# A change to a kernel

A Trainium2 kernel in raw Bass. Each change is traced through the code before it is run; then its result is given, and at the end why.

## The inputs

From the reference program:

~~~python
kernel_name = 'mk_seq_postln_d2_jaxref_r8_8be355'
~~~

The reference program's inputs, by name, type and shape:

~~~text
L0_attn_x: float32 [16, 256, 128]
L0_attn_Wqkv: float32 [128, 384]
L0_attn_Wo: float32 [128, 128]
L0_attn_bo: float32 [128]
L0_ffn_router_weight: float32 [128, 8]
L0_ffn_gate_up_proj: float32 [8, 128, 256]
L0_ffn_gate_up_proj_bias: float32 [8, 256]
L0_ffn_down_proj: float32 [8, 128, 128]
L0_ffn_down_proj_bias: float32 [8, 128]
L1_attn_Wq: float32 [256, 128]
L1_attn_Wk: float32 [256, 128]
L1_attn_Wv: float32 [128, 128]
L1_attn_Wo: float32 [128, 128]
L1_ffn_gate_w: float32 [8, 128]
L1_ffn_ln_gamma: float32 [128]
L1_ffn_ln_beta: float32 [128]
L1_ffn_fc1s: float32 [8, 512, 128]
L1_ffn_b1s: float32 [8, 512]
L1_ffn_fc2s: float32 [8, 128, 512]
L1_ffn_b2s: float32 [8, 128]
~~~

## The kernel

This version passes the check below. Parts that the changes do not touch are left out, as marked.

~~~python
from contextlib import ExitStack
from math import exp
import concourse.bass as bass
from concourse import mybir
F32 = mybir.dt.float32
BF16 = mybir.dt.bfloat16
ALU = mybir.AluOpType
ACT = mybir.ActivationFunctionType
I32 = mybir.dt.int32
U16 = mybir.dt.uint16
AX_X = mybir.AxisListType.X
P = 128
NB, T, C = 16, 256, 128
NTOK = NB * T
NTILE = NTOK // P
H, HD = 16, 8
HV = HD + 1
# ... lines 18 to 21 left out
NCH = NTOK // CH
# ... lines 23 to 96 left out
def project_layer0(nc, io, scratch, stacks, v_all, wo, bo, xn, consts):
    with ExitStack() as ctx:
        def sb(name, shape, dt=F32):
            return ctx.enter_context(nc.sbuf_tensor(name, shape, dt))
        def ps(name, shape, dt=F32):
            return ctx.enter_context(nc.psum_tensor(name, shape, dt))
        phase = consts["semaphores"]
        def sem(name):
            return phase.take(name)
# ... lines 106 to 142 left out
        half_of = [slice(2 * BUFS * i, 2 * BUFS * (i + 1)) for i in range(2)]
# ... lines 144 to 147 left out
        with nc.Block() as block:
# ... lines 149 to 194 left out
            def _(ve):
# ... lines 196 to 200 left out
                def item(c, j):
# ... lines 202 to 211 left out
                    nc.vector.tensor_tensor(roped[:, j, :], term[:, j, 0, :], term[:, j, 1, :], ALU.add).then_inc(s_rope, 1)
# ... lines 213 to 287 left out
def expert_layer0(nc, xn, stats, norm, norm_out, consts):
    ident = consts["ident"]
    with ExitStack() as ctx:
        def sb(name, shape, dt=F32):
            return ctx.enter_context(nc.sbuf_tensor(f"m0_{name}", shape, dt))
        def ps(name, shape, dt=F32):
            return ctx.enter_context(nc.psum_tensor(f"m0_{name}", shape, dt))
        phase = consts["semaphores"]
        def sem(name):
            return phase.take(f"m0_{name}")
# ... lines 298 to 305 left out
        shift = sb("shift", [P, NTILE])
# ... lines 307 to 323 left out
        s_sh = sem("shift_ready")
        s_inv = sem("spread_inverted")
# ... lines 326 to 348 left out
        groups = ((0, 2), (2, NCH))
# ... lines 350 to 352 left out
        with nc.Block() as block:
            @block.tensor
            def _(pe):
# ... lines 356 to 380 left out
                def turn_weights(c):
                    pe.wait_ge(s_wt, 1 if c < groups[0][1] else 2)
# ... lines 383 to 391 left out
                def add_bias(c):
                    pe.wait_ge(s_wT, c + 1)
                    for t in range(4):
                        here = slice(t * P, (t + 1) * P)
# ... lines 396 to 405 left out
                def reduce(n):
# ... lines 407 to 411 left out
                    for t in range(4):
                        here = slice(t * P, (t + 1) * P)
# ... lines 414 to 441 left out
            def _(ve):
                done, biased = [0], [0]
                def step(ins):
                    done[0] += 1
                    ins.then_inc(s_rt, 1)
                    ve.wait_ge(s_rt, done[0])
                def normalise(c):
                    for t in range(4 * c, 4 * c + 2):
                        nc.vector.tensor_scalar(xn[:, t, :], xn[:, t, :], stats[:, t, 0:1], norm.rstd[:, t:t + 1],
# ... lines 451 to 458 left out
                def tiles_of(group):
                    return slice(4 * groups[group][0], 4 * groups[group][1])
                def pick_first(group):
                    h = tiles_of(group)
                    order = desc[:, :].rearrange("p (o e) -> p o e", o=1).to_broadcast([P, h.stop - h.start, E])
                    m1, k1 = rs[0], rs[1]
                    ve.wait_ge(s_lk, groups[group][1])
                    step(nc.vector.reduce_max(m1[:, h, :], lg[:, h, :], AX_X))
                    step(nc.vector.tensor_tensor(ra[0][:, h, :], lg[:, h, :], wide(m1, h), ALU.is_ge))
                    step(nc.vector.tensor_tensor(ra[0][:, h, :], ra[0][:, h, :], order, ALU.mult))
                    step(nc.vector.reduce_max(k1[:, h, :], ra[0][:, h, :], AX_X))
                    step(nc.vector.tensor_tensor(ra[1][:, h, :], ra[0][:, h, :], wide(k1, h), ALU.is_equal))
                def pick_second(group):
                    h = tiles_of(group)
                    order = desc[:, :].rearrange("p (o e) -> p o e", o=1).to_broadcast([P, h.stop - h.start, E])
                    m1, m2, k2, d = rs[0], rs[2], rs[3], rs[4]
                    step(nc.vector.scalar_tensor_tensor(ra[2][:, h, :], ra[1][:, h, :], -BIG, lg[:, h, :], ALU.mult, ALU.add))
                    step(nc.vector.reduce_max(m2[:, h, :], ra[2][:, h, :], AX_X))
                    nc.vector.tensor_tensor(d[:, h, :], m2[:, h, :], m1[:, h, :], ALU.subtract).then_inc(s_ro, 1)
                    step(nc.vector.tensor_tensor(ra[3][:, h, :], ra[2][:, h, :], wide(m2, h), ALU.is_ge))
                    step(nc.vector.tensor_tensor(ra[3][:, h, :], ra[3][:, h, :], order, ALU.mult))
                    step(nc.vector.reduce_max(k2[:, h, :], ra[3][:, h, :], AX_X))
                    step(nc.vector.tensor_tensor(ra[4][:, h, :], ra[3][:, h, :], wide(k2, h), ALU.is_equal))
                def weigh_picks(group):
                    h = tiles_of(group)
                    d, p1, p2 = rs[4], rs[5], rs[6]
                    ve.wait_ge(s_ra, group + 1)
                    nc.vector.tensor_scalar(p1[:, h, :], d[:, h, :], -0.5, 0.5, ALU.mult, ALU.add).then_inc(s_rt, 1)
                    done[0] += 1
                    step(nc.vector.tensor_scalar(p2[:, h, :], d[:, h, :], 0.5, 0.5, ALU.mult, ALU.add))
                    nc.vector.tensor_tensor(ra[5][:, h, :], ra[1][:, h, :], wide(p1, h), ALU.mult).then_inc(s_rt, 1)
                    done[0] += 1
                    step(nc.vector.tensor_tensor(ra[4][:, h, :], ra[4][:, h, :], wide(p2, h), ALU.mult))
                    ve.wait_ge(s_wz, 1)
                    nc.vector.tensor_tensor(wt[:, h, 0:E], ra[5][:, h, :], ra[4][:, h, :], ALU.add).then_inc(s_wt, 1)
# ... lines 494 to 504 left out
                def accumulate(n):
                    c, e = n // E, n % E
                    ve.wait_ge(s_dn, n + 1)
                    ve.wait_ge(s_wt, 1 if c < groups[0][1] else 2)
                    after(ve, s_acc, n)
                    after(ve, s_y, biased[0])
                    for t in range(4):
                        y = xn[:, 4 * c + t, :]
                        last = nc.vector.scalar_tensor_tensor(y, ps_n[n % 2][:, t * P:(t + 1) * P], wt[:, 4 * c + t, e:e + 1], y,
                                                              ALU.mult, ALU.add)
                    last.then_inc(s_acc, 1)
                def add_bias(c, added):
                    ve.wait_ge(s_bm, c + 1)
                    ve.wait_ge(s_acc, added)
                    nc.vector.tensor_tensor(xn[:, 4 * c:4 * c + 4, :], ps_bias[c % 2][:, :].rearrange("p (t c) -> p t c", t=4),
                                            xn[:, 4 * c:4 * c + 4, :], ALU.add).then_inc(s_y, 1)
# ... lines 521 to 530 left out
                def make_shift(h):
                    nc.vector.scalar_tensor_tensor(shift[:, h], stats[:, h, 0], -1.0, norm.rstd[:, h], ALU.mult, ALU.mult).then_inc(s_sh, 1)
                normalise(0)
                make_shift(slice(0, norm.early))
                normalise(1)
                nc.vector.tensor_scalar(bup[:, :], bgu[:, :, 1], 1.0, None, ALU.add).then_inc(s_bup, 1)
# ... lines 537 to 553 left out
                for n in range(3, units):
# ... lines 555 to 559 left out
                    if n == 3:
                        accumulate(0)
                        norm.invert_rest(ve, s_inv)
                        make_shift(slice(norm.early, NTILE))
# ... lines 564 to 586 left out
            def _(act_e):
                def normalise(c):
                    t = 4 * c + 2
                    act_e.wait_ge(s_sh, 1 if t < norm.early else 2)
                    nc.scalar.activation(xn[:, t, :], xn[:, t, :], ACT.Identity, scale=norm.rstd[:, t:t + 1],
                                         bias=shift[:, t:t + 1]).then_inc(s_x1a, 1)
# ... lines 593 to 600 left out
                def runner_up(group):
                    h = slice(4 * groups[group][0], 4 * groups[group][1])
                    act_e.wait_ge(s_ro, group + 1)
# ... lines 604 to 650 left out
            def _(pool):
                for c in range(NCH):
                    t = 4 * c + 3
                    after(pool, s_inv, 12 if t >= norm.early else 0)
                    nc.gpsimd.tensor_scalar(xn[:, t, :], xn[:, t, :], stats[:, t, 0:1], norm.rstd[:, t:t + 1],
# ... lines 656 to 675 left out
def project_layer1(nc, stacks, scratch, v_all, xn, stats, norm, consts):
    ident = consts["ident"]
    with ExitStack() as ctx:
        def sb(name, shape, dt=F32):
            return ctx.enter_context(nc.sbuf_tensor(f"p1_{name}", shape, dt))
        def ps(name, shape, dt=F32):
            return ctx.enter_context(nc.psum_tensor(f"p1_{name}", shape, dt))
        phase = consts["semaphores"]
        def sem(name):
            return phase.take(f"p1_{name}")
# ... lines 686 to 693 left out
        s_inv = sem("spread_inverted")
# ... lines 695 to 709 left out
        with nc.Block() as block:
# ... lines 711 to 728 left out
            def _(pe):
                def turn(c):
# ... lines 731 to 736 left out
                turn(0)
                for c in range(NCH):
                    if c + 1 < NCH:
                        turn(c + 1)
# ... lines 741 to 750 left out
            def _(ve):
                def normalise(c):
                    for t in range(4 * c, 4 * c + 3):
                        nc.vector.tensor_scalar(xn[:, t, :], xn[:, t, :], stats[:, t, 0:1], norm.rstd[:, t:t + 1],
# ... lines 755 to 762 left out
                norm.invert_rest(ve, s_inv)
# ... lines 764 to 800 left out
            def _(pool):
                def normalise(c):
                    t = 4 * c + 3
                    after(pool, s_inv, 12 if t >= norm.early else 0)
                    nc.gpsimd.tensor_scalar(xn[:, t, :], xn[:, t, :], stats[:, t, 0:1], norm.rstd[:, t:t + 1],
# ... lines 806 to 819 left out
def invert_seed(nc, ve, sem, var, x, t, out):
    nc.vector.tensor_scalar(x, var, EPS, None, ALU.add).then_inc(sem, 1)
    ve.wait_ge(sem, 1)
    nc.vector.tensor_scalar(t.bitcast(I32), x.bitcast(I32), 1, None, ALU.logical_shift_right).then_inc(sem, 1)
    ve.wait_ge(sem, 2)
    nc.vector.tensor_scalar(out.bitcast(I32), t.bitcast(I32), -1.0, float(RSQRT_SEED), ALU.mult, ALU.add).then_inc(sem, 1)
    ve.wait_ge(sem, 3)
def invert_refine(nc, ve, sem, x, t, out, turn):
    n = 3 * turn + 3
    nc.vector.tensor_tensor(t, out, out, ALU.mult).then_inc(sem, 1)
    ve.wait_ge(sem, n + 1)
    nc.vector.scalar_tensor_tensor(t, t, -0.5, x, ALU.mult, ALU.mult).then_inc(sem, 1)
    ve.wait_ge(sem, n + 2)
    nc.vector.scalar_tensor_tensor(out, t, 1.5, out, ALU.add, ALU.mult).then_inc(sem, 1)
    ve.wait_ge(sem, n + 3)
def invert_root(nc, ve, sem, var, x, t, out):
    invert_seed(nc, ve, sem, var, x, t, out)
    for turn in range(3):
        invert_refine(nc, ve, sem, x, t, out, turn)
def finish_layer1(nc, io, xn, stats, norm, consts):
# ... lines 840 to 842 left out
    NT = NTILE
    sum_d = nc.dram_tensor("sum", [NTOK, C], F32, kind="Internal").ap()
    rows_d = nc.dram_tensor("normed", [NTOK, ROW], F32, kind="Internal").ap()
    with ExitStack() as ctx:
        def sb(name, shape, dt=F32):
            return ctx.enter_context(nc.sbuf_tensor(f"c_{name}", shape, dt))
        def ps(name, shape):
            return ctx.enter_context(nc.psum_tensor(f"c_{name}", shape, F32))
        phase = consts["semaphores"]
        def sem(name):
            return phase.take(f"c_{name}")
# ... lines 854 to 862 left out
        side = sb("side", [P, T], BF16)
        count, parted = sb("count", [P, 4], BF16), sb("parted", [P, 2], BF16)
        level, base = sb("level", [P, 4]), sb("base", [P, 4])
        flag = sb("flag", [P, 3])
        reached, thr, need, before_sel = [sb(n, [P, 1]) for n in ("reached", "thr", "need", "before_sel")]
        before = sb("before", [P, 2])
        ones = sb("ones", [P, T])
        more, equal, order, sel, rank, place = [sb(n, [P, T]) for n in ("more", "equal", "order", "sel", "rank", "place")]
        passed = sb("passed", [P, 2, CAP], BF16)
        whole, part = sb("whole", [P, T], I32), sb("part", [P, T], I32)
        low, high = sb("low", [P, T], BF16), sb("high", [P, T], BF16)
        hot_a = sb("hot_a", [P, NT, SLOTA, E], BF16)
        hot_b = sb("hot_b", [P, SLOTB, T], BF16)
        owned = sb("owned", [P, SLOTB, E])
        rows = sb("rows", [P, SLOTB], BF16)
        y = sb("y", [P, YBUFS, 4, ROW])
        kept = sb("kept", [P, 2, 4, 1])
        yT = sb("yT", [P, 2, CAP])
        hT = sb("hT", [P, 2, 4, CAP])
        ob = sb("ob", [P, 2, 4, C])
        o = sb("o", [P, 2, 4, C])
        primer = sb("primer", [P, 1])
        bns = sb("bns", [P, NT, 6])
        ostats = sb("ostats", [P, NT, 2])
        vx, vt, rstd, shift = [sb(n, [P, NT]) for n in ("vx", "vt", "rstd", "shift")]
        ps_x = [ps(f"ps_x{i}", [P, CH]) for i in range(2)]
        ps_s = ps("ps_s", [P, CH])
        ps_c = ps("ps_c", [P, CH])
        ps_t = ps("ps_t", [P, CH])
        ps_l = ps("ps_l", [P, CH])
        ps_i = ps("ps_i", [P, CH])
        ps_y, ps_h, ps_o = ps_x[0], (ps_x[1], ps_s), (ps_t, ps_l)
        found = (ps_l, ps_c)
        s_x3 = sem("tile_normalised")
        s_x3p = sem("tile_normalised_by_pool")
        s_rest = sem("spread_inverted")
        s_xp = sem("x_transposed")
        s_xT = sem("x_rows_copied")
        s_sc = sem("scores_ready")
        s_th = sem("tanh_done")
        s_score = sem("score_ready")
        s_stp = sem("score_transposed")
        s_scol = sem("score_columns_kept")
        s_v3 = sem("variance_scaled")
        s_yr = sem("row_scale_step")
        s_two = sem("x3_doubled")
        s_yn = sem("rows_normalised_by_act")
        s_ynp = sem("rows_normalised_by_pool")
        s_w = [sem(f"expert_weights_loaded{i}") for i in range(2)]
        s_d = sem("rows_stored")
        s_sd = sem("sums_stored")
        s_st = sem("vector_step")
        s_level = sem("levels_ready")
        s_cnt = sem("rows_counted")
        s_side = sem("sides_summed")
        s_tot = sem("tokens_counted")
        s_part = sem("flags_counted")
        s_pre = sem("prefixes_ready")
        s_place = sem("places_ready")
        s_ptp = sem("places_transposed")
        s_pass = sem("tiles_passed_ready")
        s_hot = sem("onehots_ready")
        s_l = sem("rows_found")
        s_rows = sem("rows_kept")
        s_ix = sem("indices_found")
        s_end = sem("indices_kept")
        s_y = [sem(f"rows_gathered{i}") for i in range(YBUFS)]
        s_yp = sem("rows_transposed")
        s_yT = sem("rows_scaled")
        s_kp = sem("row_weights_kept")
        s_h = sem("hidden_ready")
        s_g = sem("gelu_done")
        s_o = sem("output_ready")
        s_ow = sem("output_weighted")
        s_ob = sem("bias_added")
        s_sum = sem("rows_added")
        s_in = [sem(f"sum_loaded{i}") for i in range(4)]
        s_bn = sem("row_stats_taken")
        s_ag = sem("row_stats_merged")
        s_inv = [sem(f"spread_inverted{i}") for i in range(2)]
        s_sh = sem("shift_ready")
        s_n = sem("output_normalised")
        s_na = sem("output_normalised_by_act")
        s_np = sem("output_normalised_by_pool")
        s_out = sem("output_stored")
        quarter = NT // 4
        groups = ((0, 2), (2, 4))
        src, dst = [d.rearrange("(t p) c -> p t c", p=P) for d in (sum_d, io["out"])]
        def tiles(engine, i):
            first = quarter * i + sum(OUT_SPLIT[i][:engine])
            return range(first, first + OUT_SPLIT[i][engine])
        def so_far(engine, i):
            return sum(OUT_SPLIT[k][engine] for k in range(i + 1))
        with nc.Block() as block:
            @block.sync
            def _(sp):
                for e in range(2):
                    sp.dma_start(w[:, e, :], io["w1"][e, :, :]).then_inc(s_w[e], 16)
                sp.wait_ge(s_yn, NT // 2)
                sp.wait_ge(s_ynp, NT // 2)
                sp.wait_ge(s_scol, 2)
                sp.dma_start(rows_d.rearrange("(t p) c -> p t c", p=P), yn[:, :, :]).then_inc(s_d, 16)
                sp.wait_ge(s_two, 8)
                sp.dma_start(sum_d.rearrange("(t p) c -> p t c", p=P), twice[:, :, :]).then_inc(s_sd, 16)
                for e in range(2, E):
                    sp.wait_ge(s_ob, e - 1)
                    sp.dma_start(w[:, e % 2, :], io["w1"][e, :, :]).then_inc(s_w[e % 2], 16)
                sp.wait_ge(s_sum, 64 * E)
                for i in range(4):
                    here = slice(quarter * i, quarter * (i + 1))
                    sp.dma_start(xn[:, here, :], src[:, here, :]).then_inc(s_in[i], 16)
                for i in range(4):
                    here = slice(quarter * i, quarter * (i + 1))
                    after(sp, s_n, so_far(0, i))
                    sp.wait_ge(s_na, so_far(1, i))
                    sp.wait_ge(s_np, so_far(2, i))
                    sp.dma_start(dst[:, here, :], xn[:, here, :]).then_inc(s_out, 16)
                sp.wait_ge(s_out, 64)
            @block.tensor
            def _(pe):
                def turn(c):
                    pe.wait_ge(s_x3, 3 * c + 3)
                    pe.wait_ge(s_x3p, c + 1)
                    after(pe, s_xT, c - 1)
                    for t in range(4):
                        last = nc.tensor.transpose(ps_x[c % 2][:, t * P:(t + 1) * P], xn[:, 4 * c + t, :], ident[:, :])
                    last.then_inc(s_xp, 1)
                def weigh(c):
                    pe.wait_ge(s_xT, c + 1)
                    for i in range(2):
                        j, g = (2 * c + i) // 4, (2 * c + i) % 4
                        last = nc.tensor.matmul(ps_s[32 * g:32 * g + 32, 0:T], wgp[:, j, :], x3T[:, c % 2, T * i:T * i + T],
                                                start=j == 0, stop=j == 3, skip_group_check=True)
                    last.then_inc(s_sc, 1)
                turn(0)
                for c in range(1, NCH):
                    turn(c)
                    weigh(c - 1)
                weigh(NCH - 1)
                pe.wait_ge(s_score, 1)
                for half in range(2):
                    last = nc.tensor.transpose(ps_t[:, half * P:half * P + P], score[:, half * P:half * P + P], ident[:, :])
                last.then_inc(s_stp, 1)
                for r in range(ROUNDS):
                    n = 3 if r + 1 < ROUNDS else 2
                    pe.wait_ge(s_cnt, 2 * r + 2)
                    pe.wait_ge(s_side, min(r + 1, ROUNDS - 1))
                    nc.tensor.matmul(ps_c[:, 0:n], same[:, :].bitcast(BF16), count[:, 0:n], start=True, stop=True).then_inc(s_tot, 1)
                pe.wait_ge(s_part, 2)
                nc.tensor.matmul(ps_c[:, 4:6], lower[:, :].bitcast(BF16), parted[:, :], start=True, stop=True)
                nc.tensor.matmul(ps_c[:, 8:9], same[:, :].bitcast(BF16), parted[:, 0:1], start=True, stop=True).then_inc(s_pre, 1)
                pe.wait_ge(s_place, 1)
                pe.wait_ge(s_scol, 2)
                for half in range(2):
                    last = nc.tensor.transpose(ps_t[:, T + half * P:T + half * P + P], place[:, half * P:half * P + P], ident[:, :])
                last.then_inc(s_ptp, 1)
                pe.wait_ge(s_pass, 2)
                for k in range(4):
                    for half in range(2):
                        nc.tensor.matmul(ps_i[:, E * k:E * k + E], passed[:, half, k * P:k * P + P], tilew[:, :].bitcast(BF16),
                                         start=k == 0 and half == 0, stop=False, skip_group_check=True)
                for half, (b0, b1) in enumerate(HOT_PARTS):
                    pe.wait_ge(s_hot, SLOTA + b1)
                    for t in range(NT):
                        here = slice(E * t, E * t + E)
# ... lines 1028 to 1069 left out
            def _(ve):
                v, done = nc.vector, [0]
                def step(ins):
                    done[0] += 1
                    ins.then_inc(s_st, 1)
                    ve.wait_ge(s_st, done[0])
                v.tensor_copy(level[:, :], table[:, 0:4]).then_inc(s_level, 1)
                for c in range(NCH):
                    if c == 4:
                        norm.invert_rest(ve, s_rest)
                    for t in range(4 * c, 4 * c + 3):
                        v.tensor_scalar(xn[:, t, :], xn[:, t, :], stats[:, t, 0:1], norm.rstd[:, t:t + 1],
                                        ALU.subtract, ALU.mult).then_inc(s_x3, 1)
                step(v.tensor_tensor(var3[:, :], norm.rstd[:, :], norm.rstd[:, :], ALU.mult))
                v.tensor_tensor(var3[:, :], var3[:, :], stats[:, :, 1], ALU.mult).then_inc(s_v3, 1)
                ve.wait_ge(s_v3, 1)
                invert_root(nc, ve, s_yr, var3[:, :], yx[:, :], yt[:, :], yr[:, :])
                step(v.memset(ones[:, :], 1.0))
                ve.wait_ge(s_th, 1)
                v.tensor_scalar(score[:, :], tanh[:, :], 1.0, 0.5, ALU.add, ALU.mult).then_inc(s_score, 1)
                ve.wait_ge(s_score, 1)
                for r in range(ROUNDS):
                    steps = table[:, 8 * r + 4:8 * r + 8]
                    ve.wait_ge(s_level, r + 1)
                    for j in range(2):
                        v.tensor_scalar(hit[:, j, :], score[:, :], level[:, j:j + 1], 0.0, ALU.is_ge, ALU.add,
                                        accum_out=count[:, j:j + 1]).then_inc(s_cnt, 1)
                    if r + 2 < ROUNDS:
                        v.scalar_tensor_tensor(base[:, :], sides[:, 0:4], level[:, 3:4], table[:, 8 * r + 8:8 * r + 12], ALU.mult, ALU.add)\
# ... lines 1099 to 1101 left out
                    if r + 1 < ROUNDS:
                        step(v.scalar_tensor_tensor(flag[:, :], ps_c[:, 0:3], 0.0, sides[:, 4:7], ALU.add, ALU.is_ge, accum_out=reached[:, :]))
                    if r + 2 < ROUNDS:
                        v.scalar_tensor_tensor(level[:, :], steps, reached[:, 0:1], base[:, :], ALU.mult, ALU.add).then_inc(s_level, 1)
                    elif r + 2 == ROUNDS:
                        step(v.scalar_tensor_tensor(thr[:, :], steps[:, 0:1], reached[:, 0:1], level[:, 3:4], ALU.mult, ALU.add))
                        v.tensor_scalar(level[:, 0:2], table[:, 8 * r + 8:8 * r + 10], thr[:, 0:1], None, ALU.add).then_inc(s_level, 1)
                    else:
                        step(v.tensor_scalar(flag[:, 0:2], ps_c[:, 0:2], CAP - 0.5, None, ALU.is_ge))
                        v.scalar_tensor_tensor(thr[:, :], steps[:, 0:1], flag[:, 0:1], thr[:, :], ALU.mult, ALU.add).then_inc(s_st, 1)
                        done[0] += 1
                        step(v.tensor_tensor(level[:, 2:3], level[:, 1:2], flag[:, 1:2], ALU.mult))
                        step(v.tensor_tensor(thr[:, :], thr[:, :], level[:, 2:3], ALU.max))
                v.tensor_scalar(more[:, :], score[:, :], thr[:, 0:1], 0.0, ALU.is_gt, ALU.add, accum_out=parted[:, 0:1]).then_inc(s_part, 1)
                v.tensor_scalar(equal[:, :], score[:, :], thr[:, 0:1], 0.0, ALU.is_equal, ALU.add, accum_out=parted[:, 1:2]).then_inc(s_part, 1)
                ve.wait_ge(s_part, 2)
                ve.wait_ge(s_pre, 1)
                v.tensor_scalar(need[:, :], ps_c[:, 8:9], -1.0, float(CAP), ALU.mult, ALU.add).then_inc(s_st, 1)
                done[0] += 1
                step(v.tensor_copy(before[:, :], ps_c[:, 4:6]))
                v.scalar_tensor_tensor(before_sel[:, :], before[:, 1:2], need[:, 0:1], before[:, 0:1], ALU.min, ALU.add).then_inc(s_st, 1)
                done[0] += 1
                step(v.tensor_tensor_scan(order[:, :], ones[:, :], equal[:, :], before[:, 1:2], ALU.mult, ALU.add))
                step(v.scalar_tensor_tensor(sel[:, :], order[:, :], need[:, 0:1], equal[:, :], ALU.is_le, ALU.mult))
                step(v.tensor_tensor(sel[:, :], sel[:, :], more[:, :], ALU.add))
                step(v.tensor_tensor_scan(rank[:, :], ones[:, :], sel[:, :], before_sel[:, 0:1], ALU.mult, ALU.add))
                v.scalar_tensor_tensor(place[:, :], rank[:, :], -(NTOK + 1.0), sel[:, :], ALU.add, ALU.mult).then_inc(s_place, 1)
                for half in range(2):
                    v.tensor_scalar(passed[:, half, :], slot[:, :], rank[:, half * P + P - 1:half * P + P], None, ALU.is_ge).then_inc(s_pass, 1)
                ve.wait_ge(s_ptp, 1)
                step(v.tensor_scalar(whole[:, :], ps_t[:, T:2 * T], float(NTOK), None, ALU.add))
                step(v.tensor_scalar(part[:, :], whole[:, :], SLOTB - 1, None, ALU.bitwise_and))
                v.tensor_tensor(high[:, :], whole[:, :], part[:, :], ALU.subtract).then_inc(s_st, 1)
                done[0] += 1
                step(v.tensor_copy(low[:, :], part[:, :]))
                for i in range(SLOTA):
                    v.tensor_scalar(hot_a[:, :, i, :], high[:, :].rearrange("p (t e) -> p t e", e=E), float(SLOTB * i), row[:, 0:1], ALU.is_equal, ALU.mult).then_inc(s_hot, 1)
                for i in range(SLOTB):
                    v.tensor_scalar(hot_b[:, i, :], low[:, :], float(i), None, ALU.is_equal).then_inc(s_hot, 1)
                for half, (b0, b1) in enumerate(HOT_PARTS):
                    here = slice(b0, b1)
                    ve.wait_ge(s_l, half + 1)
                    step(v.tensor_tensor(owned[:, here, :], found[half][:, 0:E * (b1 - b0)].rearrange("p (b e) -> p b e", e=E), own[:, here, :], ALU.mult))
                    with nc.allow_low_precision("rows are whole numbers up to 127"):
                        v.reduce_sum(rows[:, here], owned[:, here, :], AX_X).then_inc(s_rows, 1)
                ve.wait_ge(s_ix, 1)
                v.tensor_copy(idx[:, :, :], ps_i[:, 0:4 * E].rearrange("p (k e) -> p k e", k=4)).then_inc(s_end, 1)
                def scale(e):
                    u = e % 2
                    ve.wait_ge(s_yp, e + 1)
                    after(ve, s_ow, e - 1)
                    nc.vector.tensor_copy(kept[:, u, :, :], y[:, e % YBUFS, :, C + e:C + e + 1]).then_inc(s_kp, 1)
                    after(ve, s_h, 4 * (e - 1))
                    nc.vector.tensor_scalar(yT[:, u, :], ps_y[:, :], gb[:, 0:1], gb[:, 1:2], ALU.mult, ALU.add).then_inc(s_yT, 1)
                def finish(e):
                    u = e % 2
                    ve.wait_ge(s_o, e + 1)
                    after(ve, s_ow, e - 1)
                    nc.vector.tensor_tensor(ob[:, u, :, :], ps_o[u][:, :].rearrange("p (a c) -> p a c", a=4),
                                            w[:, u:u + 1, 2 * F + 4:W1].to_broadcast([P, 4, C]), ALU.add).then_inc(s_ob, 1)
                    ve.wait_ge(s_ob, e + 1)
                    ve.wait_ge(s_kp, e + 1)
                    after(ve, s_sum, 64 * (e - 1))
                    nc.vector.tensor_tensor(o[:, u, :, :], ob[:, u, :, :],
                                            kept[:, u, :, :].to_broadcast([P, 4, C]), ALU.mult).then_inc(s_ow, 1)
                scale(0)
                for e in range(E):
                    if e + 1 < E:
                        scale(e + 1)
                    finish(e)
                def take_stats(i):
                    ve.wait_ge(s_in[i], 16)
                    for t in range(quarter * i, quarter * (i + 1)):
                        nc.vector.bn_stats(bns[:, t, :], xn[:, t, :]).then_inc(s_bn, 1)
                def merge(i):
                    ve.wait_ge(s_bn, quarter * (i + 1))
                    for t in range(quarter * i, quarter * (i + 1)):
                        nc.vector.bn_aggr(ostats[:, t, :], bns[:, t, :]).then_inc(s_ag, 1)
# ... lines 1180 to 1186 stand in the diff
                        take_stats(i)
                        merge(i)
                    invert(group)
                for i in range(4):
                    for t in tiles(0, i):
                        nc.vector.tensor_scalar(xn[:, t, :], xn[:, t, :], ostats[:, t, 0:1], rstd[:, t:t + 1],
                                                ALU.subtract, ALU.mult).then_inc(s_n, 1)
            @block.scalar
            def _(act):
                for c in range(NCH):
                    act.wait_ge(s_xp, c + 1)
                    after(act, s_sc, c - 1)
                    nc.scalar.activation(x3T[:, c % 2, :], ps_x[c % 2][:, :], ACT.Copy).then_inc(s_xT, 1)
                act.wait_ge(s_sc, NCH)
                nc.scalar.activation(tanh[:, :], ps_s[:, 0:T], ACT.Tanh).then_inc(s_th, 1)
                act.wait_ge(s_stp, 1)
                for h in range(2):
                    nc.scalar.activation(yn[:, h:NT:2, C:ROW].rearrange("p (j g) e -> p g j e", g=4),
                                         ps_t[:, h * P:h * P + P].rearrange("p (g j e) -> p g j e", g=4, e=E), ACT.Copy).then_inc(s_scol, 1)
                act.wait_ge(s_score, 1)
                def sum_sides(r):
                    act.wait_ge(s_level, r + 1)
                    with nc.allow_low_precision("sums of signs are whole numbers up to 256"):
                        nc.scalar.activation(side[:, :], score[:, :], ACT.Sign, bias=level[:, 2:3], accum_out=count[:, 2:3])\
                            .then_inc(s_side, 1)
                act.wait_ge(s_x3, 3 * NCH)
                act.wait_ge(s_x3p, NCH)
                for r in range(ROUNDS - 1):
                    sum_sides(r)
                    if r == 0:
                        act.wait_ge(s_yr, 12)
                    if r < 8:
                        for t in (4 * r, 4 * r + 2):
                            nc.scalar.activation(yn[:, t, 0:C], xn[:, t, :], ACT.Copy, scale=yr[:, t:t + 1]).then_inc(s_yn, 1)
                    else:
                        for t in (8 * r - 64, 8 * r - 60):
                            nc.scalar.activation(twice[:, t:t + 4, :], xn[:, t:t + 4, :], ACT.Copy, scale=2.0).then_inc(s_two, 1)
                nc.scalar.activation(primer[:, :], yr[:, 0:1], ACT.Gelu_apprx_tanh)
                for e in range(E):
                    after(act, s_o, e - 1)
                    act.wait_ge(s_w[e % 2], 16 * (e // 2) + 16)
                    for f in range(4):
                        act.wait_ge(s_h, 4 * e + f + 1)
                        nc.scalar.activation(hT[:, e % 2, f, :], ps_h[f % 2][:, :], ACT.Gelu_apprx_tanh,
                                             bias=w[:, e % 2, 2 * F + f:2 * F + f + 1]).then_inc(s_g, 1)
                for i in range(4):
                    act.wait_ge(s_sh, 1 if i < groups[0][1] else 2)
                    for t in tiles(1, i):
                        nc.scalar.activation(xn[:, t, :], xn[:, t, :], ACT.Identity, scale=rstd[:, t:t + 1],
                                             bias=shift[:, t:t + 1]).then_inc(s_na, 1)
            @block.gpsimd
            def _(pool):
                for c in range(NCH):
                    t = 4 * c + 3
                    after(pool, s_rest, 12 if t >= norm.early else 0)
                    nc.gpsimd.tensor_scalar(xn[:, t, :], xn[:, t, :], stats[:, t, 0:1], norm.rstd[:, t:t + 1],
                                            ALU.subtract, ALU.mult).then_inc(s_x3p, 1)
                pool.wait_ge(s_yr, 12)
                pool.wait_ge(s_x3, 3 * NCH)
                pool.wait_ge(s_x3p, NCH)
                for t in range(1, NT, 2):
                    nc.gpsimd.tensor_scalar(yn[:, t, 0:C], xn[:, t, :], yr[:, t:t + 1], None, ALU.mult).then_inc(s_ynp, 1)
                def gather(e, parts=range(4)):
                    after(pool, s_yp, e - YBUFS + 1)
                    after(pool, s_kp, e - YBUFS + 1)
                    for a in parts:
                        nc.gpsimd.indirect_dma_start(out=y[:, e % YBUFS, a, :], out_offset=None, in_=rows_d,
                                                     in_offset=bass.IndirectOffsetOnAxis(ap=idx[:, a, e:e + 1], axis=0))\
                            .then_inc(s_y[e % YBUFS], 16)
                def scatter(e):
                    pool.wait_ge(s_ow, e + 1)
                    after(pool, s_sum, 64 * e)
                    for a in range(4):
                        nc.gpsimd.indirect_dma_start(out=sum_d,
                                                     out_offset=bass.IndirectOffsetOnAxis(ap=idx[:, a, e:e + 1], axis=0),
                                                     in_=o[:, e % 2, a, :], in_offset=None, compute_op=ALU.add)\
                            .then_inc(s_sum, 16)
                pool.wait_ge(s_d, 16)
                pool.wait_ge(s_end, 1)
                for e in range(YBUFS + 1):
                    gather(e)
                pool.wait_ge(s_sd, 16)
                scatter(0)
                gather(4)
                scatter(1)
                gather(5)
                scatter(2)
                gather(6)
                scatter(3)
                gather(7, (0, 1))
                scatter(4)
# ... lines 1278 to 1283 stand in the diff
                    for t in tiles(2, i):
                        nc.gpsimd.tensor_scalar(xn[:, t, :], xn[:, t, :], ostats[:, t, 0:1], rstd[:, t:t + 1],
                                                ALU.subtract, ALU.mult).then_inc(s_np, 1)
class Norm:
    def __init__(self, nc, ctx, name, stats, phase, early):
        self.nc, self.stats, self.early = nc, stats, early
        self.ve = ctx.enter_context(nc.sbuf_tensor(f"{name}_ve", [P, NTILE], F32))
        self.t = ctx.enter_context(nc.sbuf_tensor(f"{name}_t", [P, NTILE], F32))
        self.rstd = ctx.enter_context(nc.sbuf_tensor(f"{name}_rstd", [P, NTILE], F32))
        self.s_ag = phase.take(f"{name}_row_stats_merged")
        self.s_r = phase.take(f"{name}_rstd")
    def merge(self, bns, t):
        self.nc.vector.bn_aggr(self.stats[:, t, :], bns[:, t, :]).then_inc(self.s_ag, 1)
    def seed_early(self, ve):
        h = slice(0, self.early)
        ve.wait_ge(self.s_ag, self.early)
        invert_seed(self.nc, ve, self.s_r, self.stats[:, h, 1], self.ve[:, h], self.t[:, h], self.rstd[:, h])
    def refine_early(self, ve, turn):
        h = slice(0, self.early)
        invert_refine(self.nc, ve, self.s_r, self.ve[:, h], self.t[:, h], self.rstd[:, h], turn)
    def invert_rest(self, ve, sem):
        h = slice(self.early, NTILE)
        invert_root(self.nc, ve, sem, self.stats[:, h, 1], self.ve[:, h], self.t[:, h], self.rstd[:, h])
def attend_softmax(nc, io, stacks, scratch, v_all, xn, norm, consts, wo, bo):
    fill_rows, score_rows, max_row = 6 * HD + QROWS, SROWS, 6 * HD + QROWS
    scale = HD ** -0.5
    ident, ident_bf, tri4 = consts["ident"], consts["ident_bf"], consts["tri4"]
    qst, kst = stacks
    with ExitStack() as ctx:
        def sb(name, shape, dt=F32):
            return ctx.enter_context(nc.sbuf_tensor(f"a0_{name}", shape, dt))
        def ps(name, shape, dt=F32):
            return ctx.enter_context(nc.psum_tensor(f"a0_{name}", shape, dt))
        phase = consts["semaphores"]
        def sem(name):
            return phase.take(f"a0_{name}")
        v_now = sb("v_now", [P, 2, 2, H, VW])
        prob = sb("prob", [P, 6, 1024])
        mx = sb("mx", [P, 2, 2, 4, 2])
        mres = sb("mres", [P, 2, 2, 8])
        mparts = sb("mparts", [P, 2, 2, 3, 8], BF16)
        mT = sb("mT", [48, 2, P], BF16)
        outT = sb("outT", [P, 2, T])
        rden = sb("rden", [P, 2, UH, 1])
        att = sb("att", [P, 2, H, HD])
        attT = sb("attT", [P, 2, P])
        bns = sb("bns", [P, NTILE, 6])
        pair = [ps(f"ps_pair{i}", [P, 1024]) for i in range(3)]
        ps_x = ps("ps_x", [P, 512])
        ps_y = ps("ps_y", [P, 512])
        s_st = [sem(f"stack_loaded{i}") for i in range(BUFS // 2)]
        s_mrow = [sem(f"max_rows_loaded{i}") for i in range(2)]
        s_af = sem("max_scores_ready")
        s_mx = sem("max_taken")
        s_mh = sem("max_hi_done")
        s_mr = sem("max_residual_done")
        s_mm = sem("max_mid_done")
        s_mp = sem("max_parts_done")
        s_mT = sem("max_transposed")
        s_mTc = sem("max_rows_copied")
        s_b = sem("scores_ready")
        s_e = sem("exp_done")
        s_k = sem("causal_masked")
        s_pv = sem("weighted_v_done")
        s_vz = sem("v_now_cleared")
        s_vn = sem("v_now_ready")
        s_ev = sem("out_rows_copied")
        s_tp = sem("out_transposed")
        s_xn = sem("x_loaded")
        s_bias = sem("bias_added")
        s_later = sem("later_weights_loaded")
        s_rd = sem("denominator_inverted")
        s_on = sem("out_normalised")
        s_aT = sem("attention_transposed")
        s_aTc = sem("attention_rows_copied")
        s_o = sem("output_projected")
        s_y = sem("residual_added")
        s_bn = sem("row_stats_taken")
        def head(u, m, i):
            return UH * (u % 2) + 2 * i + m
        def rows(m, n):
            return slice(64 * m, 64 * m + n)
        def bank(p, m):
            return pair[p][:, 512 * m:512 * m + 512]
        with nc.Block() as block:
            @block.sync
            def _(sp):
# ... lines 1371 to 1376 left out
                def load_x(i):
                    part = slice(NTILE // 4 * i, NTILE // 4 * (i + 1))
# ... lines 1379 to 1381 left out
                for u in range(1 - LEAD, NU):
# ... lines 1383 to 1392 left out
                    if u >= 2 and u % 2 == 0:
                        for name, dst in later[u - 2:u]:
                            sp.dma_start(dst[tuple(slice(None) for _ in dst.shape)], io[name]).then_inc(s_later, 16)
# ... lines 1396 to 1398 left out
            def _(pe):
# ... lines 1400 to 1451 left out
                def shade(f):
                    p, n, k0 = (1, 0, 2)[f], (2, 2, 4)[f], (P, P, 0)[f]
                    for m in range(2):
                        for b in range(4):
                            here = slice(32 * b, 32 * b + 32)
# ... lines 1457 to 1460 left out
                def weighted(n):
# ... lines 1462 to 1467 left out
                    for m in range(2):
                        for i in range(4):
                            part = slice(VW * i, VW * i + VW)
# ... lines 1471 to 1473 left out
                    for m in range(2):
                        for i in range(4):
                            part = slice(VW * i, VW * i + VW)
# ... lines 1477 to 1536 left out
            def _(ve):
# ... lines 1538 to 1559 left out
                def add_residual(b):
# ... lines 1561 to 1563 left out
                    nc.vector.tensor_tensor(y, ps_x[:, 0:2 * P].rearrange("p (t c) -> p t c", t=2), y, ALU.add).then_inc(s_y, 1)
# ... lines 1565 to 1572 left out
                for u in range(-LEAD, NU + 2):
# ... lines 1574 to 1585 left out
                    if u == NU:
                        norm.seed_early(ve)
                        for turn in range(3):
                            norm.refine_early(ve, turn)
# ... lines 1590 to 1624 left out
            def _(pool):
# ... lines 1626 to 1647 left out
                def take_v(b):
# ... lines 1649 to 1651 left out
                    for m in range(2):
                        ins = nc.gpsimd.tensor_copy(dst[:, :, 48 * m:48 * m + HV], src[:, :, m, :])
                    ins.then_inc(s_vn, 1)
                def add_bias(b):
                    if b % 4 == 0:
                        pool.wait_ge(s_xn, 4 * b + 16)
                    nc.gpsimd.tensor_tensor(xn[:, 2 * b:2 * b + 2, :], xn[:, 2 * b:2 * b + 2, :],
                                            bo[:, :, :].to_broadcast([P, 2, C]), ALU.add).then_inc(s_bias, 1)
# ... lines 1660 to 1674 left out
def attend_taylor(nc, stacks, scratch, v_all, xn, norm, consts, wo):
# ... lines 1676 to 1679 left out
    with ExitStack() as ctx:
        def sb(name, shape, dt=F32):
            return ctx.enter_context(nc.sbuf_tensor(f"a1_{name}", shape, dt))
        def ps(name, shape, dt=F32):
            return ctx.enter_context(nc.psum_tensor(f"a1_{name}", shape, dt))
        phase = consts["semaphores"]
        def sem(name):
            return phase.take(f"a1_{name}")
# ... lines 1688 to 1724 left out
        with nc.Block() as block:
# ... lines 1726 to 1815 left out
            def _(ve):
                nc.vector.memset(v_now[:, :, :, :, :], 0.0).then_inc(s_vz, 1)
                for q in range(2):
                    nc.vector.tensor_scalar(seen_n[:, q, :, 0], consts["later"]["row"][:, :], q * P + 1.0, 2.0 * DEN_EPS, ALU.add, ALU.add)\
# ... lines 1820 to 1829 left out
                def normalise(u):
# ... lines 1831 to 1833 left out
                    nc.vector.tensor_tensor(den[:, :, :, :], src[:, :, :, HD:HV], seen_n[:, :, :, :].to_broadcast([P, 2, UH, 1]), ALU.add).then_inc(s_de, 1)
                    ve.wait_ge(s_pre, u // 2 + 1)
                    nc.vector.tensor_tensor(num[:, :, :, :], src[:, :, :, 0:HD], pre[:, (u // 2) % 2, :, h0:h0 + UH, :], ALU.add).then_inc(s_num, 1)
# ... lines 1837 to 1845 left out
                def add_residual(b):
                    ve.wait_ge(s_o, b + 1)
                    y = xn[:, 2 * b:2 * b + 2, :]
                    nc.vector.tensor_tensor(y, ps_z[:, 0:2 * P].rearrange("p (t c) -> p t c", t=2), y, ALU.add).then_inc(s_y, 1)
# ... lines 1850 to 1863 left out
                for u in range(1, NU + 2):
# ... lines 1865 to 1878 left out
                    if u == NU:
                        norm.seed_early(ve)
                        for turn in range(3):
                            norm.refine_early(ve, turn)
# ... lines 1883 to 1890 left out
            def _(pool):
# ... lines 1892 to 1901 left out
                def take_v(b):
# ... lines 1903 to 1905 left out
                    for m in range(2):
                        ins = nc.gpsimd.tensor_copy(dst[:, :, 48 * m:48 * m + HV], src[:, :, m, :])
                    ins.then_inc(s_vn, 1)
# ... lines 1909 to 1916 left out
def program(nc, io):
    with ExitStack() as ctx:
        def sb(name, shape, dt=F32):
            return ctx.enter_context(nc.sbuf_tensor(name, shape, dt))
# ... lines 1921 to 2025 left out
~~~

## The check

Each version is built for the chip and then run in the instruction-level simulator with its race detector on. The run must end, and the outputs must be finite and agree with the reference within bounds. A version can fail by a data race, a semaphore race, a deadlock, NaN or inf, wrong values, a read of memory that it has not written, or a refusal by the build. The simulator fills memory that was never written with NaN and refuses most reads of bytes that still belong to an earlier tile. The race detector takes semaphore waits and drains, with what follows from them, as order. Queue order serves between TensorE's matmuls and transposes, except in the row-tile case below; on another engine it does not order a compute instruction's write after an earlier compute instruction's read, whatever the distance. It also counts as data races, when nothing orders them, two engines on one PSUM bank and 32-partition quadrant, reads included; two matmuls from different row tiles of one tiling mode into one bank and quadrant; and two Pool instructions in which different Q7 cores both read or both write the same 16 partitions, the cores being counted from each operand's start partition. A wait on an engine's compute instruction covers its earlier compute instructions. Most reads of SBUF or PSUM bytes last written under another tensor's name are refused, padding included.

## Change 1, to the kernel above

~~~diff
--- before.py
+++ after.py
@@ -1180,7 +1180,11 @@
                 def invert(group):
                     h = slice(quarter * groups[group][0], quarter * groups[group][1])
                     ve.wait_ge(s_ag, h.stop)
-                    invert_root(nc, ve, s_inv[group], ostats[:, h, 1], vx[:, h], vt[:, h], rstd[:, h])
+                    invert_seed(nc, ve, s_inv[group], ostats[:, h, 1], vx[:, h], vt[:, h], rstd[:, h])
+                    if group == 0:
+                        return
+                    for turn in range(3):
+                        invert_refine(nc, ve, s_inv[group], vx[:, h], vt[:, h], rstd[:, h], turn)
                     nc.vector.scalar_tensor_tensor(shift[:, h], ostats[:, h, 0], -1.0, rstd[:, h], ALU.mult, ALU.mult).then_inc(s_sh, 1)
                 for group in range(2):
                     for i in range(*groups[group]):
@@ -1278,6 +1282,20 @@
                 gather(7, (2, 3))
                 for e in range(5, E):
                     scatter(e)
+                refined = [3]
+                def step(ins):
+                    refined[0] += 1
+                    ins.then_inc(s_inv[0], 1)
+                    pool.wait_ge(s_inv[0], refined[0])
+                h = slice(quarter * groups[0][0], quarter * groups[0][1])
+                pool.wait_ge(s_inv[0], 3)
+                for turn in range(3):
+                    step(nc.gpsimd.tensor_tensor(vt[:, h], rstd[:, h], rstd[:, h], ALU.mult))
+                    step(nc.gpsimd.tensor_tensor(vt[:, h], vt[:, h], vx[:, h], ALU.mult))
+                    step(nc.gpsimd.tensor_scalar(vt[:, h], vt[:, h], -0.5, 1.5, ALU.mult, ALU.add))
+                    step(nc.gpsimd.tensor_tensor(rstd[:, h], rstd[:, h], vt[:, h], ALU.mult))
+                step(nc.gpsimd.tensor_scalar(vt[:, h], rstd[:, h], -1.0, None, ALU.mult))
+                nc.gpsimd.tensor_tensor(shift[:, h], ostats[:, h, 0], vt[:, h], ALU.mult).then_inc(s_sh, 1)
                 for i in range(4):
                     pool.wait_ge(s_sh, 1 if i < groups[0][1] else 2)
                     pool.wait_ge(s_in[i], 16)
~~~

### Trace

1. Hunks in order.
 - First hunk, vector queue, `invert`: `invert_root` is split into `invert_seed` plus three `invert_refine` turns. Group 0 returns after the seed, so its refinement and its `shift` write leave the vector queue. Touched: `vx`, `vt`, `rstd`, `ostats`, `shift`, `s_inv[0]`, `s_inv[1]`, `s_sh`.
 - Second hunk, Pool queue, after the last `scatter(e)`: wait for `s_inv[0]` at 3, twelve refining instructions, a negation, then `shift[:, h]` with an increment of `s_sh`. Touched: `vt`, `rstd`, `vx`, `ostats`, `shift`, columns 0 to 15.

2. Shapes first. NTOK = 16 * 256 = 4096, so NTILE = 32 = NT and `quarter` = 8. The local `groups = ((0, 2), (2, 4))` gives h = 0:16 for group 0 and 16:32 for group 1. In the Pool code h is 0:16. All the new operands are [128, 16] fp32 tensors in SBUF; `ostats[:, h, 0]` has a step of two elements. None is in PSUM, which Pool could not reach. The ALU operations mult and add appear in Pool instructions of the printed code too. The operands are legal.

3. Are `s_inv[0]` and its two writers ordered? `invert_seed` increments at 1, 2 and 3 and the vector queue waits for each. Pool does `pool.wait_ge(s_inv[0], 3)` before its first increment, so nothing of Pool's can stand in for a seed increment. Then `refined` goes 4, 5, ... 15 over three turns of four, and 16 on the negation. Each `step` waits for its own value. For group 0 the vector queue stops waiting at 3, and Pool's increments need that 3 already reached. This semaphore has one possible meaning at each wait.

4. Does Pool read settled bytes? `vx[:, 0:16]` is written by the first seed instruction and `rstd[:, 0:16]` by the third, both before count 3. `ostats[:, 0:16, 0]` comes from `bn_aggr`, and the vector queue waits `s_ag` at 16 before seeding, so that order carries through to Pool. The vector queue's later group 1 work uses columns 16:32 of `vx`, `vt` and `rstd`, so it is disjoint from Pool's.

5. Is the arithmetic the same? Pool computes vt = r*r, vt = r*r*x, vt = 1.5 - 0.5*r*r*x, r = r*vt. `invert_refine` computes t = r*r, t = -0.5*t*x, out = (t + 1.5)*out. These are the same Newton turn, three times. The shift is ostats mean times -r, equal to the former product. Values hold if the order holds.

6. Pool neighbours. The Trainium skill's GPSIMD page says consecutive Pool instructions are not a barrier between Q7 cores; each dependent pair here has a wait in `step`, and all operands start at partition 0. The final `shift` write reads `vt` after count 16. No fault inside this chain.

7. Now `s_sh`. Before the change both increments came from the vector queue in program order: group 0's made 1, group 1's made 2. Now group 0's increment is issued by Pool, `nc.gpsimd.tensor_tensor(shift[:, h], ...).then_inc(s_sh, 1)`, and group 1's still by the vector queue at the end of `invert(1)`. Is there an order between them?

8. Follow the vector queue after it returns from `invert(0)`: i = 2 waits `s_in[2]`, takes stats for tiles 16 to 23, merges; i = 3 does the same for 24 to 31; then `s_ag` at 32, the seed and refinement waiting on `s_inv[1]` up to 12, then the increment of `s_sh`. None of these waits names anything Pool increments after its `s_inv[0]` wait. Pool, for its part, waits on nothing from group 1 before its own `s_sh` increment. The two increments are unordered.

9. The consumers: scalar runs `act.wait_ge(s_sh, 1 if i < groups[0][1] else 2)`. For i = 0 the value is 1. It is meant to say that columns 0:16 of `rstd` and `shift` are ready, yet the vector queue's group 1 increment alone also makes 1. In that case scalar would read `rstd` and `shift` of early tiles while Pool is still refining. If Pool is quick, as seems likely from the loads and sixteen `bn_stats` the vector queue has yet to do, the value still does not identify its source. No wait closes this: scalar has no other wait on Pool here. Waits for 2 (i = 2, 3) need both increments and are sound. Pool's own wait at 1 has the same ambiguity, although its own chain precedes it.

10. The vector queue's final loop is a second place: `for t in tiles(0, i)` reads `rstd[:, t:t + 1]` with no wait on `s_sh` or on Pool's last `s_inv[0]` values. If the vector engine owns a tile in quarters 0 or 1, that read is unordered with Pool's refinement. `OUT_SPLIT` stands in lines left out, and `after(sp, s_n, so_far(0, i))` hints that its early shares may be zero, so whether such a tile exists is not shown. Any such read comes after the vector queue's own `s_sh` increment in program order.

11. Is there a deadlock? `s_sh` reaches 2 in every order, since Pool needs only seed values and the scatters, and the vector queue never waits for Pool here. The run ends, and `s_out` reaches 64.

12. Weighing: the chain inside Pool is sound, but `s_sh` now has two unordered incrementing engines and a wait at 1 that either can meet, on every schedule. The possible data race on `rstd` in the vector loop depends on hidden shares and comes later in that queue; the scalar data race is a consequence of the same ambiguous wait. The forecast is a semaphore race on `s_sh`, with a data race as the runner-up.

Verdict before the run: it fails with a semaphore race (chance of passing: 4 in 100).

### Result

The version failed with a semaphore race.

~~~text
SemaphoreRace: DVE (I-12714) increments semaphore 154:c_shift_ready from 1 to 2 and is not ordered after Activation (I-12884)'s wait for it >= 1, which can be met by Pool (I-13181) (incremented it to 1) and also by this update: on hardware the wait may pass after either.
~~~

## Trying a fix

Steps 7 to 9 found it: semaphore 154, c_shift_ready, has DVE's I-12714 and Pool's I-13181 unordered, and Activation's I-12884 waits for 1. Group 0 needs its own count, `s_inv[0]` at 17. The same count closes step 10's possible read in the vector loop.

~~~diff
--- before.py
+++ after.py
@@ -1193,4 +1193,6 @@
                     invert(group)
                 for i in range(4):
+                    if i < groups[0][1] and len(tiles(0, i)) > 0:
+                        ve.wait_ge(s_inv[0], 17)
                     for t in tiles(0, i):
                         nc.vector.tensor_scalar(xn[:, t, :], xn[:, t, :], ostats[:, t, 0:1], rstd[:, t:t + 1],
@@ -1235,5 +1237,5 @@
                                              bias=w[:, e % 2, 2 * F + f:2 * F + f + 1]).then_inc(s_g, 1)
                 for i in range(4):
-                    act.wait_ge(s_sh, 1 if i < groups[0][1] else 2)
+                    act.wait_ge(*((s_inv[0], 17) if i < groups[0][1] else (s_sh, 1)))
                     for t in tiles(1, i):
                         nc.scalar.activation(xn[:, t, :], xn[:, t, :], ACT.Identity, scale=rstd[:, t:t + 1],
@@ -1296,7 +1298,7 @@
                     step(nc.gpsimd.tensor_tensor(rstd[:, h], rstd[:, h], vt[:, h], ALU.mult))
                 step(nc.gpsimd.tensor_scalar(vt[:, h], rstd[:, h], -1.0, None, ALU.mult))
-                nc.gpsimd.tensor_tensor(shift[:, h], ostats[:, h, 0], vt[:, h], ALU.mult).then_inc(s_sh, 1)
+                nc.gpsimd.tensor_tensor(shift[:, h], ostats[:, h, 0], vt[:, h], ALU.mult).then_inc(s_inv[0], 1)
                 for i in range(4):
-                    pool.wait_ge(s_sh, 1 if i < groups[0][1] else 2)
+                    pool.wait_ge(*((s_inv[0], 17) if i < groups[0][1] else (s_sh, 1)))
                     pool.wait_ge(s_in[i], 16)
                     for t in tiles(2, i):
~~~

`s_inv[0]` counts 3 seed steps, 12 refinements, the negation and the shift, so 17 comes only from Pool's last write. `s_sh` then has one increment, from the vector queue. Pool waits on nothing behind the new vector wait, so no deadlock arises. No semaphore is added. A miscounted step or a fault hidden in left-out lines remains possible but looks unlikely. Chance of passing: 92 in 100.

The patched version passed the check.

The run confirms that waits on `s_inv[0]` at 17 and on `s_sh` at 1 build and pass the check; the patched version was not run on a chip. The patch cures the fault and keeps the refinement on Pool. The guarded vector wait is not proven by itself: `OUT_SPLIT` is left out, so it may emit nothing. Where it does emit a wait, a count of 15 would cover `rstd`, which is all that loop needs from Pool; 17 also waits for the negation and the shift.

## Why change 1 failed

The rule behind the message: a wait must not be meetable by either of two increments that are not ordered against each other. An increment that the wait did not count is safe when it is ordered after the wait, or after the increments that the wait counted; group 1's increment was ordered after neither. Before the change both increments of `s_sh` came from the vector queue, group 0's first, so a count of 1 meant group 0.

On a chip, the code allows harm: if DVE came first, scalar could read `rstd` and `shift` of columns 0 to 15 before Pool finished them, as engines meet only through semaphores. Not run.

The trace in hindsight. The forecast was right, and for the cause reported. Steps 7 to 9 decided it. Recounted, the `s_inv[0]` sequence of 3 seed counts, 12 refining steps and one negation to 16 holds, and so does h = 0:16; in the patched version the shift write makes it 17. Step 10 rested on `OUT_SPLIT`, which is left out; the patched version guards that loop with a wait that exists only where the vector queue owns an early tile, so its pass does not settle whether such a tile exists. The guess in step 9 that Pool would be quick fits the message, where Pool made the value 1.

To carry over. When one of two increments of a counting semaphore moves to another engine, check whether the two increments are still ordered; if they are not, a wait for the lower count no longer says which producer finished.
